# A change to a kernel

A Trainium2 kernel in raw Bass. Each change is traced through the code before it is run; then its result is given, and at the end why.

## The inputs

From the reference program:

~~~python
kernel_name = 'mk_decoder_preln_d1_seqx_r4_6b45a3'
~~~

The reference program's inputs, by name, type and shape:

~~~text
x: float32 [8, 512, 256]
ctx_1024: float32 [8, 512, 256]
mask_Bx1xSxS2_ik1: int32 [8, 1, 512, 512]
L0_attn_W_qkv: float32 [256, 768]
L0_attn_b_qkv: float32 [768]
L0_attn_W_out: float32 [256, 256]
L0_attn_b_out: float32 [256]
L0_xattn_adj: float32 [512, 512]
L0_xattn_Wq: float32 [256, 256]
L0_xattn_bq: float32 [256]
L0_xattn_Wk: float32 [256, 256]
L0_xattn_bk: float32 [256]
L0_xattn_Wv: float32 [256, 256]
L0_xattn_bv: float32 [256]
L0_xattn_Wo: float32 [256, 256]
L0_xattn_bo: float32 [256]
L0_ffn_gate_w: float32 [8, 256]
L0_ffn_gate_b: float32 [8]
L0_ffn_w1: float32 [8, 512, 256]
L0_ffn_b1: float32 [8, 512]
L0_ffn_w3: float32 [8, 512, 256]
L0_ffn_b3: float32 [8, 512]
L0_ffn_w2: float32 [8, 256, 256]
L0_ffn_b2: float32 [8, 256]
L0_ffn_sw1: float32 [512, 256]
L0_ffn_sb1: float32 [512]
L0_ffn_sw3: float32 [512, 256]
L0_ffn_sb3: float32 [512]
L0_ffn_sw2: float32 [256, 256]
L0_ffn_sb2: float32 [256]
~~~

## The kernel

This version passes the check below. Parts that the changes do not touch are left out, as marked.

~~~python
from contextlib import ExitStack
import concourse.bass as bass
from concourse import mybir
ALU = mybir.AluOpType
ACT = mybir.ActivationFunctionType
F32 = mybir.dt.float32
BF16 = mybir.dt.bfloat16
I32 = mybir.dt.int32
U32 = mybir.dt.uint32
AX_X = mybir.AxisListType.X
P = 128
B, S, D = 8, 512, 256
HEADS, HD = 16, 16
TT = S // P
DK = D // P
NE = 8
# ... lines 17 to 23 left out
QUAD = 4
NQUAD = HEADS // QUAD
UNITS = HEADS * TT
Q_SLOTS = (0, 1, 2, 0, 1, 0)
K_SLOTS = (0, 0, 0, 1, 1, 2)
NS = len(Q_SLOTS)
EPS = 1e-5
FILL = -1e30
HUGE = 3e38
class Scope:
    def __init__(self, nc, ctx, tag):
        self.nc, self.ctx, self.tag = nc, ctx, tag
        self.sems = []
    def sb(self, name, shape, dt=F32):
        return self.ctx.enter_context(self.nc.sbuf_tensor(f"{self.tag}_{name}", shape, dt))
    def ps(self, name, shape, dt=F32):
        return self.ctx.enter_context(self.nc.psum_tensor(f"{self.tag}_{name}", shape, dt))
    def sem(self, name):
        self.sems.append(self.nc.alloc_semaphore(name=f"{self.tag}_{name}"))
        return self.sems[-1]
    def end(self):
        self.nc.clear_and_free_semaphores(self.sems)
        self.nc.all_engine_barrier()
def wait_apart(eng, k, sem, value):
    eng.wait_ge(sem, value)
    eng.sem_inc(k["passed"], 1)
def over_batches(eng, body, n=B):
# ... lines 51 to 53 left out
def prepare_weights(nc, ctx, early, w, k):
    keep = Scope(nc, ctx, "k")
    k["passed"] = keep.sem("passed")
    k["ident"] = keep.sb("ident", [P, P])
# ... lines 58 to 61 left out
    k["identb"] = keep.sb("identb", [P, P], BF16)
    k["eps"] = keep.sb("eps", [P, 1])
    k["causal"] = keep.sb("causal", [P, TT, S])
# ... lines 65 to 74 left out
    with ExitStack() as c:
# ... lines 76 to 85 left out
        with nc.Block() as block:
# ... lines 87 to 102 left out
            def _(pool):
                nc.gpsimd.memset(k["ident"][:], 0.0).then_inc(ident_z, 1)
                nc.gpsimd.memset(k["causal"][:], 0.0).then_inc(causal_0, 1)
                pool.wait_ge(ident_z, 1)
                nc.gpsimd.affine_select(out=k["ident"][:], in_=k["ident"][:], compare_op=ALU.not_equal, fill=1.0,
                                        base=0, pattern=[[-1, P]], channel_multiplier=1).then_inc(ident_ok, 1)
                pool.wait_ge(causal_0, 1)
                nc.gpsimd.affine_select(out=k["causal"][:], in_=k["causal"][:], compare_op=ALU.is_ge,
                                        fill=FILL, base=0, pattern=[[P, TT], [-1, S]],
                                        channel_multiplier=1).then_inc(causal_1, 1)
                pool.wait_ge(causal_1, 1)
# ... lines 114 to 128 left out
            def _(dve):
                nc.vector.memset(k["eps"][:], EPS).then_inc(kept, 1)
                dve.wait_ge(ident_ok, 1)
                nc.vector.tensor_copy(k["identb"][:], k["ident"][:]).then_inc(identb_ok, 1)
                dve.wait_ge(loaded, 14 * 16)
                sc = float((2 * D) ** -0.5)
# ... lines 135 to 153 left out
        last = nc.vector.bn_stats(stats[:, t], x_of(t))
# ... lines 155 to 157 left out
        last = nc.vector.bn_aggr(mv[:, t], stats[:, t])
# ... lines 159 to 169 left out
def project_self(nc, w, k, scratch):
    with ExitStack() as c:
# ... lines 172 to 176 left out
        qkv = s.sb("qkv", [P, TT, 3 * D])
        tp = s.ps("tp", [P, DK, S])
        acc = s.ps("acc", [P, 2, 2 * S])
# ... lines 180 to 185 left out
        with nc.Block() as block:
            def load(sp, b):
                for t in range(TT):
                    sp.dma_start(x[:, t], xr[bass.ds(b, 1), t].rearrange("o p d -> (o p) d")).then_inc(x_in[t], 16)
            def store(sp, b):
                for t in range(TT):
                    sp.wait_ge(qkv_done, b * TT + t + 1)
                    sp.dma_start(out[bass.ds(b, 1), t].rearrange("o p d -> (o p) d"), qkv[:, t]).then_inc(stored[t], 16)
            @block.sync
            def _(sp):
                load(sp, 0)
                def batch(b):
                    sp.wait_ge(xn_done, b * TT + TT)
                    load(sp, b + 1)
                    store(sp, b)
                over_batches(sp, batch, B - 1)
                store(sp, B - 1)
                for t in range(TT):
                    sp.wait_ge(stored[t], 16 * B)
# ... lines 205 to 218 left out
            def _(dve):
                norm(dve, 0)
                def batch(b):
                    norm(dve, b + 1)
                    add_bias(dve, b)
                over_batches(dve, batch, B - 1)
                add_bias(dve, B - 1)
            @block.scalar
            def _(act):
                def batch(b):
                    norm_sqrt(nc, act, k, mv, sd, mv_done, sd_done, b)
                    for c_ in range(DK):
                        act.wait_ge(turned, b + 1)
                        if c_ == 0:
                            act.wait_ge(acc_done, b * TT)
                        nc.scalar.copy(xnT[:, c_], tp[:, c_]).then_inc(xnT_done, 1)
                over_batches(act, batch)
# ... lines 236 to 258 left out
def split_self(nc, w, k, scratch):
    with ExitStack() as c:
        s = Scope(nc, c, "ss")
        G = 2
        GH = HEADS // G
        src = s.sb("src", [P, G, TT, 2, GH, HD])
        parts = s.sb("parts", [P, 2 * G, 3, S], BF16)
        rest = s.sb("rest", [P, 2 * G, S])
# ... lines 267 to 273 left out
        U = 2 * G
        with nc.Block() as block:
            def load(sp, b, g):
                for t in range(TT):
                    for qk in range(2):
                        sp.dma_start(src[:, g, t, qk], rows_of[bass.ds(b, 1), g, t, :, :, qk * HD:(qk + 1) * HD].rearrange(
                            "o p h e -> (o p) h e")).then_inc(src_in[g], 16)
            @block.sync
            def _(sp):
                for g in range(G):
                    load(sp, 0, g)
                def batch(b):
                    for g in range(G):
                        sp.wait_ge(turned, b * U + 2 * g + 2)
                        load(sp, b + 1, g)
                over_batches(sp, batch, B - 1)
            @block.gpsimd
            def _(pool):
                def batch(b):
                    for u in range(U):
                        wait_apart(pool, k, lo_done, b * U + u + 1)
                        pool.dma_start(out[bass.ds(b, 1), u % 2, :, (u // 2) * P:(u // 2 + 1) * P].rearrange("o c p s -> (o p) c s"),
                                       parts[:, u]).then_inc(stored[u], 16)
                over_batches(pool, batch)
                for u in range(U):
                    pool.wait_ge(stored[u], 16 * B)
# ... lines 300 to 314 left out
            def _(act):
                def batch(b):
                    for u in range(U):
                        act.wait_ge(turned, b * U + u + 1)
                        act.wait_ge(stored[u], b * 16)
                        nc.scalar.copy(parts[:, u, 0], tp[:, u]).then_inc(hi_done, 1)
                        act.wait_ge(rest_done, b * U + u + 1)
                        nc.scalar.copy(parts[:, u, 1], rest[:, u]).then_inc(mid_done, 1)
                over_batches(act, batch)
            @block.vector
            def _(dve):
                def batch(b):
                    for u in range(U):
                        dve.wait_ge(hi_done, b * U + u + 1)
                        nc.vector.tensor_tensor(rest[:, u], tp[:, u], parts[:, u, 0], ALU.subtract).then_inc(rest_done, 1)
                        dve.wait_ge(mid_done, b * U + u + 1)
                        nc.vector.tensor_tensor(parts[:, u, 2], rest[:, u], parts[:, u, 1], ALU.subtract).then_inc(lo_done, 1)
                over_batches(dve, batch)
        s.end()
def load_stacks(sp, parts, b, q, slot, stacks):
    hs = slice(q * QUAD * HD, (q + 1) * QUAD * HD)
    for which, (dst, slots, sem) in enumerate(stacks):
        for n, part in enumerate(slots):
            sp.dma_start(dst[n * HD:(n + 1) * HD, slot],
                         parts[bass.ds(b, 1), which, part, hs].rearrange("o (h e) s -> (o e) h s", e=HD)
                         ).then_inc(sem[slot], 16)
def attention(nc, w, k, scratch, cross):
    with ExitStack() as c:
        s = Scope(nc, c, "xa" if cross else "sa")
        NSC, NPT, NA, NP_, NM = 2, 4, 4, 8, UNITS
        TURN, COPY = 3, 4
        PV_AT = (7, 11, 15, 3)
        qs = s.sb("qs", [NS * HD, 2, QUAD, S], BF16)
        ks = s.sb("ks", [NS * HD, 2, QUAD, S], BF16)
        v = s.sb("v", [P, 2, QUAD, TT, 32])
        neg = s.sb("neg", [P, NA, S])
        nmax = s.sb("nmax", [P, NM])
        prob = s.sb("prob", [P, NP_, S])
        pT = s.sb("pT", [P, 2, QUAD, TT, TT, P])
        oT = s.sb("oT", [P, S])
        rsum = s.sb("rsum", [P, TT, QUAD])
        o = s.sb("o", [P, 2, TT * QUAD, HD])
        sc = s.ps("sc", [P, NSC, S])
        ptp = s.ps("ptp", [P, NPT, S])
        acc = s.ps("acc", [P, S])
        otp = s.ps("otp", [P, S])
        if cross:
            adj = s.sb("adj", [P, TT, S])
            mask = s.sb("mask", [P, TT, S], I32)
            fill = s.sb("fill", [P, TT, S])
# ... lines 365 to 370 left out
        q_in, k_in, v_in, o_out = ([s.sem(f"{n}{i}") for i in range(2)] for n in ("q_in", "k_in", "v_in", "o_out"))
        (ones_done, sc_done, neg_done, prob_done, turned, copied_d, copied_a, pv_done, oT_done, oturned, rsum_done,
         o_done) = (s.sem(n) for n in ("ones_done", "sc_done", "neg_done", "prob_done", "turned", "copied_d",
                                       "copied_a", "pv_done", "oT_done", "oturned", "rsum_done", "o_done"))
        QU = QUAD * TT
# ... lines 376 to 388 left out
        def steps(emit):
            def run(eng):
                emit(eng, 0, range(UNITS), True)
                with eng.Fori(1, B) as b:
                    emit(eng, b, range(UNITS), False)
                emit(eng, B - 1, range(UNITS, UNITS + 2 * QU), False)
            return run
        parts = scratch["parts"]
        if cross:
            vrows = scratch["v"].rearrange("(b t p) (q h e) -> b q t p h e", b=B, p=P, h=QUAD, e=HD)
        else:
            vrows = scratch["qkv"].rearrange("(b q n p) f -> b q p n f", b=B, q=NQUAD, p=P)
        with nc.Block() as block:
# ... lines 402 to 426 left out
            def _(sp):
                sp.wait_ge(ones_done, 1)
                if cross:
                    sp.dma_start(adj[:], w["adj"].rearrange("(t p) s -> p t s", p=P)).then_inc(adj_in, 16)
                loads(sp, 0, True)
                with sp.Fori(1, B) as b:
                    loads(sp, b, False)
# ... lines 434 to 463 left out
            def pe_steps(pe, b, js, first):
                for j in js:
                    q, jj, t = j // QU, j % QU, j % TT
                    if j < UNITS:
                        h, W = jj // TT, width(t)
# ... lines 469 to 472 left out
                        if not (first and j < NSC):
                            pe.wait_ge(neg_done, b * UNITS + j - NSC + 1)
                        nc.tensor.matmul(sc[:, j % NSC, 0:W],
                                         qs[:, q % 2, h, t * P:(t + 1) * P], ks[:, q % 2, h, 0:W],
                                         start=True, stop=True).then_inc(sc_done, 1)
                    i = j - TURN
                    if not (first and i < 0) and i < UNITS:
                        it = i % TT
                        pe.wait_ge(prob_done, b * UNITS + i + 1)
                        if not (first and i < NPT):
                            wait_copied(pe, b, i - NPT)
                        for kt in range(width(it) // P):
                            last = nc.tensor.transpose(ptp[:, i % NPT, kt * P:(kt + 1) * P],
                                                       prob[:, i % NP_, kt * P:(kt + 1) * P], k["ident"][:])
                        last.then_inc(turned, 1)
                    back = 1 if jj >= PV_AT[0] else 2
                    if jj in PV_AT and not (first and q < back) and q - back < NQUAD:
                        pq, kt = q - back, PV_AT.index(jj)
                        if kt == 0:
                            wait_copied(pe, b, pq * QU + QU - 1)
                            pe.wait_ge(v_in[pq % 2], (2 * b + pq // 2 + 1) * 16 * (TT if cross else 1))
                            if not (first and pq < 1):
                                pe.wait_ge(oT_done, b * NQUAD + pq)
                        t0 = 0 if cross else kt
                        for h in range(QUAD):
                            last = nc.tensor.matmul(acc[32 * h:32 * h + 32, t0 * P:S], v[:, pq % 2, h, kt, :],
                                                    pT[:, pq % 2, h, t0:TT, kt, :], start=kt == 0, stop=kt == TT - 1,
                                                    tile_position=(0, 32 * h))
                        if kt == TT - 1:
                            last.then_inc(pv_done, 1)
                    if jj == 6 and not (first and q < 2) and q - 2 < NQUAD:
                        pe.wait_ge(oT_done, b * NQUAD + q - 1)
                        if not (first and q < 3):
                            pe.wait_ge(o_done, b * NQUAD + q - 2)
                        for t_ in range(TT):
                            last = nc.tensor.transpose(otp[:, t_ * P:(t_ + 1) * P], oT[:, t_ * P:(t_ + 1) * P], k["ident"][:])
                        last.then_inc(oturned, 1)
            block.tensor(steps(pe_steps))
            def dve_steps(dve, b, js, first):
                for j in js:
                    q, jj, t = j // QU, j % QU, j % TT
                    if j < UNITS:
                        W = width(t)
                        if cross and j == 0 and first:
                            dve.wait_ge(adj_in, 16)
                        if cross and j < TT:
                            dve.wait_ge(fill_done, b * TT + j + 1)
                            nc.vector.scalar_tensor_tensor(bias[:, j], fill[:, j], 1.0, adj[:, j], ALU.mult,
                                                           ALU.add).then_inc(bias_done, 1)
                            dve.wait_ge(bias_done, b * TT + j + 1)
                        if not (first and j < NA):
                            dve.wait_ge(prob_done, b * UNITS + j - NA + 1)
                        wait_apart(dve, k, sc_done, b * UNITS + j + 1)
                        nc.vector.tensor_tensor_reduce(out=neg[:, j % NA, 0:W], in0=sc[:, j % NSC, 0:W],
                                                       in1=bias[:, t, 0:W], scale=-1.0, scalar=HUGE, op0=ALU.add,
                                                       op1=ALU.min, accum_out=nmax[:, j % NM:j % NM + 1]
                                                       ).then_inc(neg_done, 1)
                    i = j - COPY
                    if not (first and i < 0) and i < UNITS and on_dve(i):
                        copy_out(dve, nc.vector.tensor_copy, copied_d, b, i, first)
                    if jj == 8 and not (first and q < 2) and q - 2 < NQUAD:
                        pq = q - 2
                        dve.wait_ge(oturned, b * NQUAD + pq + 1)
                        if not (first and pq < 2):
                            dve.wait_ge(o_out[pq % 2], (2 * b + pq // 2) * 16)
                        ov = otp[:].rearrange("p (n e) -> p n e", e=32)
                        rs = rsum[:].rearrange("p t h -> p (t h)")
                        if cross:
                            m0 = (pq * QU) % NM
                            nm = nmax[:, m0:m0 + QU].rearrange("p (h t) -> p t h", t=TT)
                            nc.vector.scalar_tensor_tensor(den[:], nm, -FILL / 2, ov[:, :, HD].rearrange(
                                "p (t h) -> p t h", h=QUAD), ALU.is_lt, ALU.mult).then_inc(den_done, 1)
                            dve.wait_ge(den_done, b * NQUAD + pq + 1)
                            nc.vector.reciprocal(inv[:], den[:]).then_inc(inv_done, 1)
                            dve.wait_ge(inv_done, b * NQUAD + pq + 1)
                            nc.vector.scalar_tensor_tensor(rsum[:], nm, -FILL / 2, inv[:], ALU.is_lt,
                                                           ALU.mult).then_inc(rsum_done, 1)
                        else:
                            nc.vector.reciprocal(rs, ov[:, :, HD]).then_inc(rsum_done, 1)
                        dve.wait_ge(rsum_done, b * NQUAD + pq + 1)
                        to, of = o[:, pq % 2], ov[:, :, 0:HD]
                        by = rsum[:].rearrange("p t (h o) -> p (t h) o", o=1).broadcast_to([P, TT * QUAD, HD])
                        if not cross:
                            to = to.rearrange("p (h t) e -> p t h e", t=TT)
                            of, by = (a.rearrange("p (t h) e -> p t h e", t=TT) for a in (of, by))
                        nc.vector.tensor_tensor(to, of, by, ALU.mult).then_inc(o_done, 1)
            def copy_out(eng, copy, sem, b, i, first):
                iq, ih, it = i // QU, (i % QU) // TT, i % TT
                eng.wait_ge(turned, b * UNITS + i + 1)
                if i % QU < 2 and not (first and iq < 2):
                    eng.wait_ge(pv_done, b * NQUAD + iq - 1)
                W = width(it)
                copy(pT[:, iq % 2, ih, it, 0:W // P].rearrange("p a s -> p (a s)"), ptp[:, i % NPT, 0:W]).then_inc(sem, 1)
            block.vector(steps(dve_steps))
            def act_steps(act, b, js, first):
                for j in js:
                    q, jj, t = j // QU, j % QU, j % TT
                    if j < UNITS:
                        W = width(t)
                        act.wait_ge(neg_done, b * UNITS + j + 1)
                        if not (first and j < NP_):
                            act.wait_ge(turned, b * UNITS + j - NP_ + 1)
                        nc.scalar.activation(prob[:, j % NP_, 0:W], neg[:, j % NA, 0:W], ACT.Exp,
                                             bias=nmax[:, j % NM:j % NM + 1], scale=-1.0).then_inc(prob_done, 1)
                    i = j - COPY
                    if not (first and i < 0) and i < UNITS and not on_dve(i):
                        copy_out(act, nc.scalar.copy, copied_a, b, i, first)
                    if jj == 4 and not (first and q < 2) and q - 2 < NQUAD:
# ... lines 581 to 586 stand in the diff
def batch_rows(ap, b, n=B):
    return ap.rearrange("(b t p) f -> b p t f", b=n, p=P)[bass.ds(b, 1)].rearrange("o p t f -> (o p) t f")
def turn_batch(nc, pe, k, dst, src, ready, ready_base, done):
    for t in range(TT):
        if ready is not None:
            pe.wait_ge(ready, ready_base + t + 1)
        for c_ in range(DK):
            last = nc.tensor.transpose(dst[:, c_, t * P:(t + 1) * P], src[:, t, c_ * P:(c_ + 1) * P], k["ident"][:])
    last.then_inc(done, 1)
def project_cross(nc, w, k, scratch):
    with ExitStack() as c:
        s = Scope(nc, c, "pc")
        U = 4
        UNIT = ((1, 0), (1, 1), (0, 0), (0, 1))
        x, o, cx, xn, x1 = (s.sb(n, [P, TT, D]) for n in ("x", "o", "cx", "xn", "x1"))
        oT, cT, xnT = (s.sb(n, [P, DK, S]) for n in ("oT", "cT", "xnT"))
        vv = s.sb("v", [P, TT, D])
        full, rest = s.sb("full", [P, U, S]), s.sb("rest", [P, U, S])
        parts = s.sb("parts", [P, U, 3, S], BF16)
        stats, mv, sd, rstd = (s.sb("stats", [P, TT, 6]), s.sb("mv", [P, TT, 2]), s.sb("sd", [P, TT]),
                               s.sb("rstd", [P, TT]))
        tp, at, qk = s.ps("tp", [P, DK, S]), s.ps("at", [P, TT, D]), s.ps("qk", [P, 2, S])
        vp = s.ps("vp", [P, TT, D])
        (x_in, o_in, cx_in, x1_out, v_out, xb_done, turned, tp_free, at_done, x1_done, stats_done, mv_done, sd_done,
         rstd_done, xn_done, qk_done, full_done, hi_done, rest_done, mid_done, lo_done, vp_done, v_done) = (
            s.sem(n) for n in (
# ... lines 613 to 615 left out
        parts_out = [s.sem(f"parts_out{u}") for u in range(U)]
        xrows = w["x"].rearrange("b s d -> (b s) d")
        crows = w["ctx"].rearrange("b s d -> (b s) d")
        with nc.Block() as block:
            def load(sp, b):
                sp.dma_start(o[:], batch_rows(scratch["o"], b)).then_inc(o_in, 16)
                sp.dma_start(x[:], batch_rows(xrows, b)).then_inc(x_in, 16)
                sp.dma_start(cx[:], batch_rows(crows, b)).then_inc(cx_in, 16)
            @block.sync
            def _(sp):
                load(sp, 0)
                with sp.Fori(1, B) as b:
                    wait_apart(sp, k, turned, b * 3 - 1)
                    sp.wait_ge(x1_done, b * TT)
                    load(sp, b)
            def store_parts(pool, b, u):
                which, g = UNIT[u]
                wait_apart(pool, k, lo_done, b * U + u + 1)
                pool.dma_start(scratch["parts"][bass.ds(b, 1), which, :, g * P:(g + 1) * P].rearrange("o c p s -> (o p) c s"),
                               parts[:, u]).then_inc(parts_out[u], 16)
            @block.gpsimd
            def _(pool):
                def batch(b):
                    pool.wait_ge(x_in, b * 16 + 16)
                    for t in range(TT):
                        nc.gpsimd.tensor_tensor(x[:, t], x[:, t], k["bout"][:], ALU.add).then_inc(xb_done, 1)
                    wait_apart(pool, k, x1_done, b * TT + TT)
                    pool.dma_start(batch_rows(scratch["x1"], b), x1[:]).then_inc(x1_out, 16)
# ... lines 644 to 646 left out
                    pool.dma_start(batch_rows(scratch["v"], b), vv[:]).then_inc(v_out, 16)
# ... lines 648 to 663 left out
            def _(pe):
                def batch(b):
# ... lines 666 to 670 left out
                    for t in range(TT):
                        for c_ in range(DK):
                            last = nc.tensor.matmul(at[:, t], oT[:, c_, t * P:(t + 1) * P], k["wout"][:, c_],
# ... lines 674 to 690 left out
            def _(act):
# ... lines 692 to 695 left out
                def full_and_hi(b, u):
                    which, g = UNIT[u]
                    act.wait_ge(qk_done, b * U + u + 1)
                    nc.scalar.activation(full[:, u], qk[:, u % 2], ACT.Identity, bias=k["bqk"][:, which, g:g + 1],
                                         scale=1.0 if which else float(HD) ** -0.5).then_inc(full_done, 1)
# ... lines 701 to 756 left out
def route(nc, w, k, scratch):
    with ExitStack() as c:
# ... lines 759 to 762 left out
        oT, xnT = (s.sb(n, [P, DK, S]) for n in ("oT", "xnT"))
# ... lines 764 to 779 left out
        with nc.Block() as block:
            def load(sp, b):
                sp.dma_start(o[:], batch_rows(scratch["o"], b)).then_inc(o_in, 16)
                sp.dma_start(x[:], batch_rows(scratch["x1"], b)).then_inc(x_in, 16)
            @block.sync
            def _(sp):
                load(sp, 0)
                sp.wait_ge(ones_done, 2)
                for i in range(ROUTED // TT):
                    sp.dma_start(batch_rows(xs[B * S:NTILES * P], i, ROUTED // TT), zeros[:]).then_inc(zeros_out, 16)
                with sp.Fori(1, B) as b:
                    wait_apart(sp, k, turned, b * 2 - 1)
                    sp.wait_ge(x2_done, b * TT)
                    load(sp, b)
                sp.wait_ge(zeros_out, 16 * (ROUTED // TT))
# ... lines 795 to 845 left out
            def _(dve):
# ... lines 847 to 850 left out
                def batch(b):
# ... lines 852 to 861 left out
                    steps = [0]
                    def then(ins):
                        steps[0] += 1
                        ins.then_inc(g_step, 1)
                        wait_apart(dve, k, g_step, b * GATE_STEPS + steps[0])
                    def wide(a):
                        return a.rearrange("p (t o) -> p t o", o=1).broadcast_to([P, TT, NE])
# ... lines 869 to 905 left out
def load_experts(nc, w, k, ctx):
# ... lines 907 to 911 left out
    with ExitStack() as c:
# ... lines 913 to 919 left out
        G = 2 * DK + MF
# ... lines 921 to 924 left out
            def _(sp):
                for e in range(NX):
                    for dst, name in ((k["b13"][:, e, 0], "b1"), (k["b13"][:, e, 1], "b3"), (k["b2"][:, e], "b2")):
                        n = dst.shape[1]
                        sp.dma_start(dst, src(name, e).rearrange("(o f) -> o f", o=1).broadcast_to([P, n])).then_inc(small_in, 16)
                sp.wait_ge(small_in, 16 * 3 * NX)
            @block.gpsimd
            def _(pool):
                for e in range(NX):
                    if e >= 2:
                        pool.wait_ge(turned, G * (e - 1))
                    for n, name in enumerate(("w1", "w3")):
                        pool.dma_start(raw13[:, e % 2, n], src(name, e).rearrange("(c p) d -> p c d", p=P)
                                       ).then_inc(raw_in[e % 2], 16)
                    pool.dma_start(raw2[:, e % 2], src("w2", e).rearrange("(c p) f -> p c f", p=P)
                                   ).then_inc(raw_in[e % 2], 16)
# ... lines 941 to 954 left out
                            last = nc.tensor.transpose(tp[:, n % 8, i * P:(i + 1) * P], a, k["ident"][:])
# ... lines 956 to 965 left out
            def _(dve):
                copies(dve, nc.vector.tensor_copy, 0, copied_d)
            @block.scalar
            def _(act):
                copies(act, nc.scalar.copy, 1, copied_a)
        s.end()
def assign(nc, k):
    with ExitStack() as c:
        s = Scope(nc, c, "as")
        TB = B * TT
# ... lines 976 to 981 left out
        base, slot, slotm, hit, hitw = (s.sb(n, [P, TB, NE]) for n in ("base", "slot", "slotm", "hit", "hitw"))
# ... lines 983 to 986 left out
        with nc.Block() as block:
            @block.gpsimd
            def _(pool):
                nc.gpsimd.memset(tri[:], 1.0).then_inc(made, 1)
                pool.wait_ge(made, 1)
                nc.gpsimd.affine_select(out=tri[:], in_=tri[:], compare_op=ALU.is_gt, fill=0.0, base=0,
                                        pattern=[[1, P]], channel_multiplier=-1).then_inc(tri_done, 1)
                nc.gpsimd.memset(ones[:], 1.0).then_inc(tri_done, 1)
                nc.gpsimd.iota(iota_i[:], pattern=[[1, ROUTED]], base=0, channel_multiplier=0).then_inc(tri_done, 1)
            @block.tensor
            def _(pe):
                pe.wait_ge(tri_done, 2)
                sel = k["sel"][:].rearrange("p t e -> p (t e)")
                nc.tensor.matmul(pre[:, 0:TB * NE], tri[:], sel, start=True, stop=True)
                nc.tensor.matmul(tot[:, 0:TB * NE], ones[:], sel, start=True, stop=True).then_inc(counted, 1)
# ... lines 1002 to 1004 left out
                def then(ins):
                    n[0] += 1
                    ins.then_inc(step, 1)
                    dve.wait_ge(step, n[0])
# ... lines 1009 to 1053 left out
def experts(nc, k, scratch):
    ALPHA, LIMIT = 1.702, 7.0
    R = 4
    UP, GATE, DOWN, STORE = 1, 2, 4, 9
    with ExitStack() as c:
# ... lines 1059 to 1081 left out
        def back(j, q, n):
            jj, qq = j + (q - n) // R, (q - n) % R
# ... lines 1084 to 1099 left out
        with nc.Block() as block:
            def load(sp, j, q):
                wait_if(sp, xturned, R * (j - 1) + q + 1)
                wait_if(sp, cwc_done, R * (j - 1) + q + 1)
                sp.dma_start(xg[:, q], xs_t[bass.ds(j, 1), q].rearrange("o p f -> (o p) f")).then_inc(x_in[q], 16)
            @block.sync
            def _(sp):
                def group(j):
                    for q in range(R):
                        store = back(j, q, STORE)
                        if store:
                            jj, qq, i = store
# ... lines 1112 to 1145 left out
            def _(pe):
                def step(j, q, es):
                    here, up, down = back(j, q, 0), back(j, q, UP), back(j, q, DOWN)
                    if here:
                        jj, qq, i = here
# ... lines 1151 to 1156 left out
                    if down:
                        jj, qq, i = down
# ... lines 1159 to 1164 left out
                    if up:
                        jj, qq, i = up
# ... lines 1167 to 1174 left out
                    if down:
                        jj, qq, i = down
# ... lines 1177 to 1185 left out
            def _(act):
                def step(j, q, es):
                    here, gate, down = (back(j, q, n) for n in (0, GATE, DOWN))
                    if here:
                        jj, qq, i = here
# ... lines 1191 to 1193 left out
                    if down:
                        jj, qq, i = down
# ... lines 1196 to 1198 left out
                    if gate:
                        jj, qq, i = gate
# ... lines 1201 to 1205 left out
            def _(dve):
                def step(j, q, es):
                    up, gate, down = back(j, q, UP), back(j, q, GATE), back(j, q, DOWN)
                    if gate:
                        jj, qq, i = gate
# ... lines 1211 to 1218 left out
                    if up:
                        jj, qq, i = up
                        e = es[q - UP + DOWN]
                        dve.wait_ge(x_in[qq], 16 * jj + 16)
                        nc.vector.tensor_copy(cwc[:, qq:qq + 1], xg[:, qq, D:D + 1]).then_inc(cwc_done, 1)
                        dve.wait_ge(h_done, i + 1)
                        for n, h in enumerate((t1, t3)):
                            nc.vector.tensor_tensor(h[:], hp[:, qq % 2, n], of_expert(k["b13"], e)[:, n],
                                                    ALU.add).then_inc(t_done, 1)
                        dve.wait_ge(t_done, 2 * i + 2)
                        nc.vector.tensor_tensor(hh[:], t1[:], t3[:], ALU.mult).then_inc(hh_done, 1)
# ... lines 1230 to 1233 left out
                    if down:
                        jj, qq, i = down
                        e = es[q]
                        wait_if(dve, y_out[qq], 16 * jj)
                        dve.wait_ge(y_done, i + 1)
                        nc.vector.scalar_tensor_tensor(ysb[:, qq], of_expert(k["b2"], e), cwc[:, qq:qq + 1],
                                                       yp[:, qq % 2, 0:D], ALU.mult, ALU.add).then_inc(ysb_done, 1)
                groups(dve, step, mybir.EngineType.DVE)
        s.end()
def combine(nc, k, scratch, out):
    with ExitStack() as c:
        s = Scope(nc, c, "cb")
# ... lines 1246 to 1248 left out
        x_in, ab_in, r_out = ([s.sem(f"{n}{i}") for i in range(2)] for n in ("x_in", "ab_in", "r_out"))
        filled, added, step1, step2 = (s.sem(n) for n in ("filled", "added", "step1", "step2"))
        ys = scratch["ys"]
        orow = out.rearrange("b s d -> (b s) d")
        def pairs(eng, body):
            for h in range(2):
                body(0, h, h)
            with eng.Fori(1, B // 2) as j:
                for h in range(2):
                    body(j, h, j * 2 + h)
        def wait_if(eng, sem, value):
            if not isinstance(value, int) or value > 0:
                eng.wait_ge(sem, value)
        with nc.Block() as block:
            @block.sync
            def _(sp):
                def body(j, h, b):
                    wait_if(sp, added, 2 * j + h - 1)
                    sp.dma_start(x2[:, h], batch_rows(scratch["x2"], b)).then_inc(x_in[h], 16)
                    sp.dma_start(sh[:, h], batch_rows(ys[0:B * S], b)).then_inc(x_in[h], 16)
                pairs(sp, body)
            @block.gpsimd
            def _(pool):
                def body(j, h, b):
                    wait_if(pool, ab_in[h], j * (16 * 2 * TT))
                    nc.gpsimd.tensor_copy(idx[:, h], k["slots"][:, :, bass.ds(b * TT, TT)]).then_inc(filled, 1)
                    wait_if(pool, added, 2 * j + h - 1)
                    wait_apart(pool, k, filled, 2 * j + h + 1)
                    for n in range(2):
                        for t in range(TT):
                            pool.indirect_dma_start(ab[:, h, n, t], None, ys,
                                                    bass.IndirectOffsetOnAxis(ap=idx[:, h, n, t:t + 1], axis=0)
# ... lines 1281 to 1283 left out
            def _(dve):
                def body(j, h, b):
# ... lines 1286 to 1289 left out
                    nc.vector.tensor_tensor(res[:, h].rearrange(flat), x2[:, h].rearrange(flat), sh[:, h].rearrange(flat),
                                            ALU.add).then_inc(step1, 1)
                    dve.wait_ge(ab_in[h], j * (16 * 2 * TT) + 16 * 2 * TT)
                    dve.wait_ge(step1, n * 2 + 1)
                    nc.vector.tensor_tensor(res[:, h].rearrange(flat), res[:, h].rearrange(flat),
                                            ab[:, h, 0].rearrange(flat), ALU.add).then_inc(step1, 1)
                    dve.wait_ge(step1, n * 2 + 2)
                    nc.vector.tensor_tensor(res[:, h].rearrange(flat), res[:, h].rearrange(flat),
                                            ab[:, h, 1].rearrange(flat), ALU.add).then_inc(added, 1)
                pairs(dve, body)
            @block.scalar
            def _(act):
                def body(j, h, b):
                    act.wait_ge(added, 2 * j + h + 1)
                    act.dma_start(batch_rows(orow, b), res[:, h]).then_inc(r_out[h], 16)
                pairs(act, body)
                for h in range(2):
                    act.wait_ge(r_out[h], 16 * B // 2)
        s.end()
def decoder_layer(nc, w, out):
    def dram(name, shape, dt=F32):
        return nc.dram_tensor(name, shape, dt).ap()
    scratch = {
        "qkv": dram("scratch_qkv", [B * HEADS * S, 3 * HD]),
        "parts": dram("scratch_parts", [B, 2, 3, D, S], BF16),
        "o": dram("scratch_o", [B * S, D]),
        "x1": dram("scratch_x1", [B * S, D]),
        "v": dram("scratch_v", [B * S, D]),
        "x2": dram("scratch_x2", [B * S, D]),
        "xs": dram("scratch_xs", [NTILES * P, ROW]),
        "ys": dram("scratch_ys", [NTILES * P, D]),
    }
    k = {}
    with ExitStack() as ctx:
        with ExitStack() as early:
# ... lines 1325 to 1331 stand in the diff
            assign(nc, k)
        with ExitStack() as weights:
            load_experts(nc, w, k, weights)
            experts(nc, k, scratch)
        combine(nc, k, scratch, out)
_INS = {
    "x": "x", "ctx_1024": "ctx", "mask_Bx1xSxS2_ik1": "mask",
    "L0_attn_W_qkv": "W_qkv", "L0_attn_b_qkv": "b_qkv", "L0_attn_W_out": "W_out", "L0_attn_b_out": "b_out",
    "L0_xattn_adj": "adj", "L0_xattn_Wq": "Wq", "L0_xattn_bq": "bq", "L0_xattn_Wk": "Wk", "L0_xattn_bk": "bk",
    "L0_xattn_Wv": "Wv", "L0_xattn_bv": "bv", "L0_xattn_Wo": "Wo", "L0_xattn_bo": "bo",
    "L0_ffn_gate_w": "gate_w", "L0_ffn_gate_b": "gate_b", "L0_ffn_w1": "w1", "L0_ffn_b1": "b1", "L0_ffn_w3": "w3",
    "L0_ffn_b3": "b3", "L0_ffn_w2": "w2", "L0_ffn_b2": "b2", "L0_ffn_sw1": "sw1", "L0_ffn_sb1": "sb1",
    "L0_ffn_sw3": "sw3", "L0_ffn_sb3": "sb3", "L0_ffn_sw2": "sw2", "L0_ffn_sb2": "sb2",
}
def kernel(**inputs):
    import numpy as _np
    import concourse.bacc as _bacc
    from concourse import mybir as _mybir
    from concourse.bass_utils import run_bass_kernel_spmd as _run
    nc = _bacc.Bacc("TRN2", target_bir_lowering=False, num_devices=1)
    arrays, w = {}, {}
    for name, short in _INS.items():
        a = _np.ascontiguousarray(inputs[name])
# ... lines 1355 to 1360 left out
~~~

## The check

Each version is built for the chip and then run in the instruction-level simulator with its race detector on. The run must end, and the outputs must be finite and agree with the reference within bounds. A version can fail by a data race, a semaphore race, a deadlock, NaN or inf, wrong values, a read of memory that it has not written, or a refusal by the build. The simulator fills memory that was never written with NaN and refuses most reads of bytes that still belong to an earlier tile.

## Change 1, to the kernel above

~~~diff
--- before.py
+++ after.py
@@ -581,6 +581,243 @@
                         act.wait_ge(pv_done, b * NQUAD + q - 1)
                         if not (first and q < 3):
                             act.wait_ge(oturned, b * NQUAD + q - 2)
+                        nc.scalar.copy(oT[:], acc[:]).then_inc(oT_done, 1)
+            block.scalar(steps(act_steps))
+        s.end()
+def attention_causal(nc, w, k, scratch):
+    with ExitStack() as c:
+        s = Scope(nc, c, "sa")
+        NSC, NST, DEPTH = 2, 4, NS * HD
+        QU = QUAD * TT
+        PV_AT, LAST = (2, 5, 8, 11), 4
+        NC = 3
+        qs = s.sb("qs", [DEPTH + NC, NQUAD, QUAD, S], BF16)
+        ks = s.sb("ks", [DEPTH + NC, NQUAD, QUAD, S], BF16)
+        v = s.sb("v", [P, NQUAD, QUAD * TT, 32])
+        neg = s.sb("neg", [P, 2, S])
+        nmax = s.sb("nmax", [P, NQUAD, TT * QUAD])
+        mrest, mrest2 = s.sb("mrest", [P, TT * QUAD]), s.sb("mrest2", [P, TT * QUAD])
+        mparts = s.sb("mparts", [P, TT, NC, QUAD], BF16)
+        mrow = s.sb("mrow", [NC * QUAD, S], BF16)
+        later = s.sb("later", [P, P], BF16)
+        pT = s.sb("pT", [P, 2, QUAD, TT, S])
+        oT = s.sb("oT", [P, S])
+        rsum = s.sb("rsum", [P, TT, QUAD])
+        o = s.sb("o", [P, 2, QUAD * TT, HD])
+        sc = s.ps("sc", [P, NSC, S])
+        st = s.ps("st", [P, NST, S])
+        acc = s.ps("acc", [P, S])
+        misc = s.ps("misc", [P, S])
+        q_in, k_in, v_in = ([s.sem(f"{n}{i}") for i in range(NQUAD)] for n in ("q_in", "k_in", "v_in"))
+        o_out = [s.sem(f"o_out{i}") for i in range(2)]
+        (ones_done, later_0, later_done, sc_done, neg_done, m_step, mparts_done, mp_done, mrow_done, m_in, st_done,
+         exp_done, pv_done, oT_done, oturned, rsum_done, o_done) = (s.sem(n) for n in (
+            "ones_done", "later_0", "later_done", "sc_done", "neg_done", "m_step", "mparts_done", "mp_done",
+            "mrow_done", "m_in", "st_done", "exp_done", "pv_done", "oT_done", "oturned", "rsum_done", "o_done"))
+        parts = scratch["parts"]
+        vrows = scratch["qkv"].rearrange("(b q n p) f -> b q p n f", b=B, q=NQUAD, p=P)
+        orows = scratch["o"].rearrange("r (c e) -> (r c) e", e=HD).rearrange("(b q n p) e -> b q p n e", b=B, q=NQUAD, p=P)
+        def steps(emit):
+            def run(eng):
+                emit(eng, 0, range(UNITS), True)
+                with eng.Fori(1, B) as b:
+                    emit(eng, b, range(UNITS), False)
+                emit(eng, B - 1, range(UNITS, UNITS + LAST * QU), False)
+            return run
+        def lagging(q, n, first):
+            return q - n if q - n < NQUAD and not (first and q < n) else None
+        with nc.Block() as block:
+            def load(sp, b, q):
+                load_stacks(sp, parts, b, q, q, ((qs, Q_SLOTS, q_in), (ks, K_SLOTS, k_in)))
+                sp.dma_start(v[:, q, :, 0:HD], vrows[bass.ds(b, 1), q, :, :, 2 * HD:3 * HD].rearrange(
+                    "o p n e -> (o p) n e")).then_inc(v_in[q], 16)
+            def put_rows(sp, b, q):
+                slot = (q - 1) % NQUAD
+                sp.wait_ge(mrow_done, b * NQUAD + q)
+                for part in range(NC):
+                    sp.dma_start(qs[DEPTH + part:DEPTH + part + 1, slot].rearrange("o h s -> o (h s)"),
+                                 mrow[part * QUAD:(part + 1) * QUAD]).then_inc(m_in, 16)
+            @block.sync
+            def _(sp):
+                def ahead(b, q):
+                    first = isinstance(b, int) and b == 0
+                    if not (first and q == 0):
+                        put_rows(sp, b, q)
+                    if q < 2:
+                        if not first:
+                            sp.wait_ge(st_done, (b - 1) * UNITS + (q + 3) * QU)
+                            sp.wait_ge(pv_done, (b - 1) * NQUAD + q + 3)
+                            load(sp, b, q + 2)
+                    else:
+                        sp.wait_ge(st_done, b * UNITS + (q - 1) * QU)
+                        sp.wait_ge(pv_done, b * NQUAD + q - 1)
+                        load(sp, b + 1, q - 2)
+                sp.wait_ge(ones_done, 3)
+                for q in range(NQUAD):
+                    load(sp, 0, q)
+                ahead(0, 0)
+                ahead(0, 1)
+                with sp.Fori(1, B) as b:
+                    ahead(b - 1, 2)
+                    ahead(b - 1, 3)
+                    ahead(b, 0)
+                    ahead(b, 1)
+                for q in (2, 3, 4):
+                    put_rows(sp, B - 1, q)
+            @block.gpsimd
+            def _(pool):
+                nc.gpsimd.memset(v[:].rearrange("p q n e -> p (q n e)"), 1.0).then_inc(ones_done, 1)
+                for a in (qs, ks):
+                    nc.gpsimd.memset(a[:].rearrange("p q h s -> p (q h s)"), 1.0).then_inc(ones_done, 1)
+                nc.gpsimd.memset(later[:], 0.0).then_inc(later_0, 1)
+                pool.wait_ge(later_0, 1)
+                nc.gpsimd.affine_select(out=later[:], in_=later[:], compare_op=ALU.is_ge, fill=FILL, base=0,
+                                        pattern=[[1, P]], channel_multiplier=-1).then_inc(later_done, 1)
+                def store(b, q):
+                    wait_apart(pool, k, o_done, b * NQUAD + q + 1)
+                    pool.dma_start(orows[bass.ds(b, 1), q].rearrange("o p n e -> (o p) n e"),
+                                   o[:, q % 2]).then_inc(o_out[q % 2], 16)
+                def split_max(b, q):
+                    first = isinstance(b, int) and b == 0
+                    n = [0]
+                    def then(ins):
+                        n[0] += 1
+                        ins.then_inc(m_step, 1)
+                        wait_apart(pool, k, m_step, (b * NQUAD + q) * 4 + n[0])
+                    def mp(part):
+                        return mparts[:, :, part]
+                    def wide(a):
+                        return a.rearrange("p (t h) -> p t h", h=QUAD)
+                    wait_apart(pool, k, neg_done, b * UNITS + (q + 1) * QU)
+                    if not (first and q == 0):
+                        wait_apart(pool, k, mp_done, b * NQUAD + q)
+                    then(nc.gpsimd.tensor_copy(mp(0), wide(nmax[:, q])))
+                    then(nc.gpsimd.tensor_tensor(wide(mrest[:]), wide(nmax[:, q]), mp(0), ALU.subtract))
+                    then(nc.gpsimd.tensor_copy(mp(1), wide(mrest[:])))
+                    then(nc.gpsimd.tensor_tensor(wide(mrest2[:]), wide(mrest[:]), mp(1), ALU.subtract))
+                    nc.gpsimd.tensor_copy(mp(2), wide(mrest2[:])).then_inc(mparts_done, 1)
+                for q in range(NQUAD):
+                    split_max(0, q)
+                with pool.Fori(1, B) as b:
+                    for q in range(NQUAD):
+                        split_max(b, q)
+                        store(b - 1, q)
+                for q in range(NQUAD):
+                    store(B - 1, q)
+                for i in range(2):
+                    pool.wait_ge(o_out[i], 16 * (B * NQUAD // 2))
+            def pe_steps(pe, b, js, first):
+                for j in js:
+                    q, jj, t = j // QU, j % QU, j % TT
+                    if j < UNITS:
+                        h, W = jj // TT, (t + 1) * P
+                        if jj == 0:
+                            pe.wait_ge(q_in[q], b * (16 * NS) + 16 * NS)
+                            pe.wait_ge(k_in[q], b * (16 * NS) + 16 * NS)
+                        if not (first and j < NSC):
+                            pe.wait_ge(neg_done, b * UNITS + j - NSC + 1)
+                        nc.tensor.matmul(sc[:, j % NSC, 0:W], qs[0:DEPTH, q, h, t * P:(t + 1) * P],
+                                         ks[0:DEPTH, q, h, 0:W], start=True, stop=True).then_inc(sc_done, 1)
+                    mq = lagging(q, 1, first)
+                    if jj == 6 and mq is not None:
+                        pe.wait_ge(mparts_done, b * NQUAD + mq + 1)
+                        if not (first and q < LAST):
+                            pe.wait_ge(o_done, b * NQUAD + q - LAST + 1)
+                        for t_ in range(TT):
+                            last = nc.tensor.matmul(misc[0:NC * QUAD, t_ * P:(t_ + 1) * P],
+                                                    mparts[:, t_].rearrange("p c h -> p (c h)"), k["identb"][:],
+                                                    start=True, stop=True)
+                        last.then_inc(mp_done, 1)
+                    i = j - 2 * QU
+                    if not (first and i < 0) and i < UNITS:
+                        iq, h, kt = i // QU, i % QU // TT, i % TT
+                        if i % QU == 0:
+                            if first and i == 0:
+                                pe.wait_ge(later_done, 1)
+                            pe.wait_ge(m_in, (b * NQUAD + iq + 1) * (16 * NC))
+                        if not (first and i < NST):
+                            pe.wait_ge(exp_done, b * UNITS + i - NST + 1)
+                        keys = ks[:, iq % NQUAD, h, kt * P:(kt + 1) * P]
+                        diag, rest = slice(kt * P, (kt + 1) * P), slice((kt + 1) * P, S)
+                        nc.tensor.matmul(st[:, i % NST, diag], k["identb"][:], later[:], start=True, stop=False)
+                        last = nc.tensor.matmul(st[:, i % NST, diag], keys, qs[:, iq % NQUAD, h, diag],
+                                                start=False, stop=True)
+                        if kt < TT - 1:
+                            last = nc.tensor.matmul(st[:, i % NST, rest], keys, qs[:, iq % NQUAD, h, rest],
+                                                    start=True, stop=True)
+                        last.then_inc(st_done, 1)
+                    pq = lagging(q, 3, first)
+                    if jj in PV_AT and pq is not None:
+                        kt = PV_AT.index(jj)
+                        if kt == 0:
+                            pe.wait_ge(exp_done, b * UNITS + (pq + 1) * QU)
+                            pe.wait_ge(v_in[pq % NQUAD], (b + pq // NQUAD + 1) * 16)
+                            if not (first and pq == 0):
+                                pe.wait_ge(oT_done, b * NQUAD + pq)
+                        for h in range(QUAD):
+                            last = nc.tensor.matmul(acc[32 * h:32 * h + 32, kt * P:S], v[:, pq % NQUAD, h * TT + kt],
+                                                    pT[:, pq % 2, h, kt, kt * P:S], start=kt == 0,
+                                                    stop=kt == TT - 1, tile_position=(0, 32 * h))
+                        if kt == TT - 1:
+                            last.then_inc(pv_done, 1)
+                    if jj == 15 and pq is not None:
+                        pe.wait_ge(oT_done, b * NQUAD + pq + 1)
+                        pe.wait_ge(mrow_done, b * NQUAD + min(q, NQUAD))
+                        if not (first and pq == 0):
+                            pe.wait_ge(o_done, b * NQUAD + pq)
+                        for t_ in range(TT):
+                            last = nc.tensor.transpose(misc[:, t_ * P:(t_ + 1) * P], oT[:, t_ * P:(t_ + 1) * P],
+                                                       k["ident"][:])
+                        last.then_inc(oturned, 1)
+            block.tensor(steps(pe_steps))
+            def dve_steps(dve, b, js, first):
+                for j in js:
+                    q, jj, t = j // QU, j % QU, j % TT
+                    if j < UNITS:
+                        h, W = jj // TT, (t + 1) * P
+                        if jj == 0 and not first:
+                            dve.wait_ge(mparts_done, b * NQUAD + q - NQUAD + 1)
+                        wait_apart(dve, k, sc_done, b * UNITS + j + 1)
+                        m = t * QUAD + h
+                        nc.vector.tensor_tensor_reduce(out=neg[:, j % 2, 0:W], in0=sc[:, j % NSC, 0:W],
+                                                       in1=k["causal"][:, t, 0:W], scale=-1.0, scalar=HUGE,
+                                                       op0=ALU.add, op1=ALU.min, accum_out=nmax[:, q, m:m + 1]
+                                                       ).then_inc(neg_done, 1)
+                    pq = lagging(q, LAST, first)
+                    if jj == 1 and pq is not None:
+                        dve.wait_ge(oturned, b * NQUAD + pq + 1)
+                        if not (first and pq < 2):
+                            dve.wait_ge(o_out[pq % 2], (2 * b + pq // 2) * 16)
+                        ov = misc[:].rearrange("p (n e) -> p n e", e=32)
+                        nc.vector.reciprocal(rsum[:].rearrange("p t h -> p (t h)"), ov[:, :, HD]).then_inc(rsum_done, 1)
+                        dve.wait_ge(rsum_done, b * NQUAD + pq + 1)
+                        by = rsum[:].rearrange("p t (h o) -> p (t h) o", o=1).broadcast_to([P, TT * QUAD, HD])
+                        nc.vector.tensor_tensor(o[:, pq % 2].rearrange("p (h t) e -> p t h e", t=TT),
+                                                ov[:, :, 0:HD].rearrange("p (t h) e -> p t h e", t=TT),
+                                                by.rearrange("p (t h) e -> p t h e", t=TT), ALU.mult).then_inc(o_done, 1)
+            block.vector(steps(dve_steps))
+            def act_steps(act, b, js, first):
+                for j in js:
+                    q, jj = j // QU, j % QU
+                    mq = lagging(q, 1, first)
+                    if jj == 7 and mq is not None:
+                        act.wait_ge(mp_done, b * NQUAD + mq + 1)
+                        if not (first and mq == 0):
+                            act.wait_ge(m_in, (b * NQUAD + mq) * (16 * NC))
+                        nc.scalar.copy(mrow[:], misc[0:NC * QUAD]).then_inc(mrow_done, 1)
+                    i = j - 2 * QU
+                    if not (first and i < 0) and i < UNITS:
+                        iq, h, kt = i // QU, i % QU // TT, i % TT
+                        if i % QU == 0 and not (first and iq < 2):
+                            act.wait_ge(pv_done, b * NQUAD + iq - 1)
+                        act.wait_ge(st_done, b * UNITS + i + 1)
+                        nc.scalar.activation(pT[:, iq % 2, h, kt, kt * P:S], st[:, i % NST, kt * P:S],
+                                             ACT.Exp).then_inc(exp_done, 1)
+                    pq = lagging(q, 3, first)
+                    if jj == 13 and pq is not None:
+                        act.wait_ge(pv_done, b * NQUAD + pq + 1)
+                        if not (first and pq == 0):
+                            act.wait_ge(oturned, b * NQUAD + pq)
                         nc.scalar.copy(oT[:], acc[:]).then_inc(oT_done, 1)
             block.scalar(steps(act_steps))
         s.end()
@@ -1325,7 +1562,7 @@
             prepare_weights(nc, ctx, early, w, k)
             project_self(nc, w, k, scratch)
             split_self(nc, w, k, scratch)
-            attention(nc, w, k, scratch, cross=False)
+            attention_causal(nc, w, k, scratch)
             project_cross(nc, w, k, scratch)
             attention(nc, w, k, scratch, cross=True)
             route(nc, w, k, scratch)
~~~

### Trace

1. Hunk 1 adds `attention_causal`. SBUF: `qs`/`ks` [99, 4, 4, 512] bf16, `v`, `neg`, `nmax`, `mrest`/`mrest2`, `mparts`, `mrow`, `later`, `pT`, `oT`, `rsum`, `o`. PSUM: `sc` 2 banks, `st` 4, `acc` 1, `misc` 1. New semaphores include `m_in`, `mp_done`, `mrow_done`, `st_done`, `exp_done`. Hunk 2 calls it in place of `attention(..., cross=False)`.

2. Space. PSUM is 2+4+1+1 = 8 banks, exactly full. SBUF per partition is about 16+16+8+4+64+2+2 KiB plus small tiles, near 114 KiB. The unchanged cross call holds about 105 KiB plus four 8 KiB tiles, so the new scope is smaller.

3. Mathematics. `nmax` is min of -(score+causal), that is -max, at column m = t*4+h. The Pool engine splits it into three bf16 parts. PE turns `mparts[:, t_]` [128, 12] against `identb` into `misc[0:12]`, row c*4+h. `put_rows` moves rows part*4..part*4+3 into `qs` partition 96+part, flattened (h s). `ks` rows 96..98 hold 1.0, so K=99 gives score - max. `later` keeps 0 where s - p >= 0, so key p is visible to query s. The orientation is right, and -1e30 through `Exp` gives 0.

4. The `st` flags. Is the diagonal lost when `rest` uses `start=True`? The diagonal group is identb with start, then keys without start, on the same columns with M=128. The later start clears bits, not data, as the Trainium skill's PSUM page states, and nothing accumulates on the diagonal afterwards. For kt=3 `rest` is empty and skipped. In `acc`, kt=0 covers columns 0..511 with start for each 32-row quadrant, and later kt add on kt*P:S. The columns read from `pT` are exactly those `Exp` wrote.

5. Unwritten bytes. `ones_done` reaches 3 after `v`, `qs`, `ks` are memset; SP waits for 3 before the first load, and PE gets there through `q_in`, `k_in`, `v_in`. Column HD of `v` stays 1.0, so the denominator is right. `later` goes through `later_0` and `later_done`, waited on by PE at i=0. `mrow` copies 512 columns, all four blocks written.

6. `sc`, `neg`, `nmax`. PE at j waits for `neg_done` j-1, covering the bank of j-2; DVE's wait on `sc_done` then also orders `neg[j%2]`. DVE at (b, q), jj=0 waits for `mparts_done` 4b+q-3, the completion of split (b-1, q), before rewriting `nmax[:, q]`. Split (b, q) waits for `neg_done` 64b+16(q+1).

7. Pool temporaries. `then` waits 1..4 within each split. The unwaited last copy reads `mrest2`; can the next split overwrite it? That split first waits for `mp_done` 4b+q, and PE's turn followed `mparts_done`, so it cannot.

8. `misc` has two users. In the first batch at Q=2, jj=6 PE rewrites `misc` with no `o_done` wait, and at Q=1, jj=15 nothing ran since pq is None. Does anything wait for ACT's copy of Q=1? At Q=2, jj=0, i=0 PE waits for `m_in` 48; those DMAs follow `mrow_done` 1, so the copy is complete. At Q=3, jj=15 PE waits for `mrow_done` 3. At Q=4, jj=6 it waits for `o_done` 1, which DVE raises at Q=4, jj=1 from `oturned` 1. The next transposes wait for `mrow_done` 4 and `o_done` 1. In the tail, q=4 needs 4B; q=5 and 6 hold at `min(q, NQUAD)`. No bank conflict is found.

9. Row DMAs. Three per quad raise `m_in` by 48. ACT's rewrite of `mrow` at quad Q-1 waits for 48(Q-1), all previous DMAs landed, so sets never overlap. Could `put_rows` hit a slot still read? For slot 0 of batch b, SP had already waited for `st_done` 64(b-1)+16 in `ahead(b-1, 2)`.

10. Loads. `ahead(b,2)` waits for `st_done` 64b+16 and `pv_done` 4b+1, then loads slot 0 for b+1. `ahead(b,0)` waits for 64(b-1)+48 and 4(b-1)+3, then loads slot 2 for b. Each slot's last readers are finished, and `q_in[q]` gains 96 per trip, matching `16 * NS`.

11. Deadlock through SP. After put 2, SP waits for `pv_done` 1, raised at Q=3, jj=11. PE reaches it with `m_in` 96 and `exp_done` 24. Put 3 follows, giving `m_in` 144, needed at Q=4, jj=0; load(1,0) is already issued. `ahead(0,3)` waits for `pv_done` 2, at Q=4, jj=11, whose turn needs `mparts_done` 4 from the prologue split. Put(1,0) gives 192, needed at Q=5. The last loop trip ends after load(B-1,3); puts 2, 3, 4 raise `m_in` to 4B*48, and the final `st` quad asks for exactly that.

12. Deadlock through Pool. DVE at Q=6, jj=1 needs `o_out[0]` 16: (2*1 + (-2)//2)*16. store(0,0) follows split(1,0), which needs `neg_done` 80 and `mp_done` 4, both met during Q=4. At the last batch all splits precede the tail stores. Final `o_out` is 16*16 each.

13. `pT`, `oT`, `o`. ACT's first exp of quad iq waits for `pv_done` 4b+iq-1, freeing the half of iq-2. PE waits for `exp_done` i-3 for `st` slot i%4. `oT` waits for `pv_done` and `oturned`. DVE's `rsum` reuse is behind `oturned`, which PE raised only after the earlier `o_done`.

14. Legality. Pool touches only SBUF. DMA touches no PSUM. ACT evacuates `misc` to bf16. Is the row DMA's [1, 2048] destination against a [4, 512] source refused? Both hold 2048 elements, with partitions on dim 0; the Trainium skill does not say that shapes must match. This stays as residual risk, as does bf16 `affine_select`.

15. The lines at 434 to 463, with the old `o` layout, are left out; the new `orows` uses the same (b, q, n, p) row order as `vrows`. No certain fault was met. The riskiest access is the reuse of `misc` in the first batch, closed by `pe.wait_ge(m_in, (b * NQUAD + iq + 1) * (16 * NC))`. The forecast is a pass.

Verdict before the run: it passes the check (chance of passing: 75 in 100).

### Result

The version passed the check.

## Why change 1 passed

A near version failed with a data race:

~~~text
PsumBankConflict: PSUM bank conflict (core 0): PE WRITE(sa_misc) and the earlier DVE READ(sa_misc) both use PSUM bank 7, partitions 0-31, and nothing orders them: the earlier instruction is DVE instruction #1327 and engine PE is only synchronized with DVE instructions through #1325.
Prior Instruction I-3302 : DVE TensorTensor wait:S[sa_rsum_done]>=30 out=[dt.float32@sa_o_set+256:[[512, 128], [16, 4], [64, 4], [1, 16]]] in=[dt.float32@sa_misc_set:[[512, 128], [32, 16], [1, 16]], dt.float32@sa_rsum_set:[[16, 128], [1, 16], [0, 16]]] op=AluOpType.mult  update:S[sa_o_done]++1
[cut]
~~~

From that version to this one:

~~~diff
--- before.py
+++ after.py
@@ -764,4 +764,6 @@
                         pe.wait_ge(oT_done, b * NQUAD + pq + 1)
                         pe.wait_ge(mrow_done, b * NQUAD + min(q, NQUAD))
+                        if not (first and pq == 0):
+                            pe.wait_ge(o_done, b * NQUAD + pq)
                         for t_ in range(TT):
                             last = nc.tensor.transpose(misc[:, t_ * P:(t_ + 1) * P], oT[:, t_ * P:(t_ + 1) * P],
~~~

`misc` is one PSUM bank with two users: the `mparts` turn at `jj == 6` and the `oT` transposes at `jj == 15`. DVE reads the transposes at the next quad's `jj == 1`, so PE must not write the bank again before that read ends. While the turn runs, its `pe.wait_ge(o_done, b * NQUAD + q - LAST + 1)` already gives the value needed at `jj == 15`: with pq = q - 3 both are b\*4 + q - 3.

The drain is where it could break. `lagging(q, 1, first)` is None at q = 5 and 6, so no turn runs there. The remaining waits, `oT_done` and `mrow_done`, say nothing of DVE's multiply. The line that holds it is `pe.wait_ge(o_done, b * NQUAD + pq)`: 28 + 2 = 30 at q = 5 and 31 at q = 6.

The near version differs only by lacking that wait. Its message shows DVE `TensorTensor` I-3302 waiting for `sa_rsum_done` >= 30, which is b = 7, pq = 1, at q = 5, `jj == 1`. It raises `o_done` to 30. The PE write is likely the first transpose at q = 5, `jj == 15`. The rule comes from the message: nothing orders a PE write and a DVE read of bank 7. The Trainium skill's PSUM page likewise forbids two engines on one bank and quadrant at once.

On a chip. No chip run of this version is shown, and a pass in the simulator leaves that open.

The trace in hindsight. The forecast was right, but its reasons missed the decisive place. Step 8 treated `misc` and reached "No bank conflict is found" for the drain from `mrow_done` alone; it did not count `o_done` 30 at q = 5 and 31 at q = 6. Step 13 used that order ("PE raised only after the earlier `o_done`") without quoting its line. Step 15 named the first-batch `m_in` wait as the closing line, while the near version's run points to the drain.

False: step 2, "about 105 KiB"; the printed cross tiles `qs` to `o` sum to 8+8+4+8+16+64+2+2 = 112 KiB, so its conclusion stands.

The result settles step 14's doubts: the build accepted the row DMA and the bf16 `affine_select`. Step 15's "old `o` layout" rested on left-out lines.

To carry over. When two uses share a PSUM bank in a software pipeline, recount the waits in the drain, where one use no longer runs and takes its wait with it; each remaining writer must still be ordered after the last reader, as here by its own `o_done` wait.
